# A change to a kernel

A Trainium2 kernel in Tile. Each change is traced through the code before it is run; then its result is given, and at the end why.

## The inputs

From the reference program:

~~~python
kernel_name = 'mk_conv_preact_d2_conv_nhwc96_29db72'
~~~

The reference program's inputs, by name, type and shape:

~~~text
x: float32 [1, 64, 64, 96]
L0_conv_in_proj_w: float32 [96, 384]
L0_conv_conv_w: float32 [192, 1, 3, 3]
L0_conv_conv_b: float32 [192]
L0_conv_x_proj_w: float32 [192, 38]
L0_conv_dt_proj_w: float32 [6, 192]
L0_conv_dt_proj_b: float32 [192]
L0_conv_A_log: float32 [192, 16]
L0_conv_D_skip: float32 [192]
L0_conv_out_proj_w: float32 [192, 96]
L0_conv_ln_g: float32 [192]
L0_conv_ln_b: float32 [192]
L1_conv_W_in: float32 [384, 96]
L1_conv_conv_w: float32 [192, 3]
L1_conv_conv_b: float32 [192]
L1_conv_W_x: float32 [38, 192]
L1_conv_W_dt: float32 [192, 6]
L1_conv_b_dt: float32 [192]
L1_conv_A_log: float32 [192, 16]
L1_conv_D: float32 [192]
L1_conv_W_out: float32 [96, 192]
~~~

## The kernel

This version passes the check below. Parts that the changes do not touch are left out, as marked.

~~~python
import itertools
from contextlib import ExitStack
import numpy as np
import concourse.bass as bass
import concourse.tile as tile
from concourse import mybir
from concourse._compat import with_exitstack
from concourse.masks import make_identity
F32 = mybir.dt.float32
BF16 = mybir.dt.bfloat16
AF = mybir.ActivationFunctionType
ALU = mybir.AluOpType
PSUM = bass.MemoryType.PSUM
DRAM = bass.MemoryType.DRAM
H = W = 64
L = H * W
C = 96
DI = 192
NS = 16
R = 6
E = R + 2 * NS
P = 128
HALF = DI - P
GRP = 3
NB = 512
NCH = L // NB
CH = 1024
NSC = L // CH
# ... lines 29 to 34 left out
CW = CH + NB
B_ROWS, DT_ROW, C_ROW = 96, 96, 96 + R
ROWS = C_ROW + NS
CB, DTB, DSK, LNG, LNB, ALOG = 0, 2, 4, 6, 8, 10
NVEC = ALOG + NS + NS // 2
# ... lines 40 to 42 left out
    at = (nodes + 1) / 2
# ... lines 44 to 50 left out
DIRS = 4
WT = 192
WIN = WCLASS[0][2]
# ... lines 54 to 57 left out
    at = (nodes + 1) / 2
# ... lines 59 to 66 left out
def free(ap, *dims, at=0):
    return bass.AP(ap.tensor, ap.offset + at, [list(ap.ap[0]), *(list(d) for d in dims)])
def window_classes(t):
    found, at = [], 0
# ... lines 71 to 76 left out
    part, (step, n) = ap.ap
    return bass.AP(ap.tensor, ap.offset + (n - 1) * step, [list(part), [-step, n]])
def group_norm_scale(nc, sb, ps, grp, stats, name):
    mv = sb.tile([C, 2], F32, name=f"mv_{name}")
    nc.vector.bn_aggr(mv, stats)
    mean, dev, rstd = (sb.tile([C, 1], F32, name=f"{x}_{name}") for x in ("mean", "dev", "rstd"))
# ... lines 83 to 88 left out
    nc.tensor.matmul(p1, grp, dev, start=True, stop=True)
# ... lines 90 to 99 left out
    lay = {}
# ... lines 101 to 105 left out
        lay[key] = [
            sb.tile([P, n], F32, name=f"{key}0_{name}"),
            sb.tile([HALF, n], F32, name=f"{key}1_{name}"),
        ]
# ... lines 110 to 112 left out
def load_layer1(nc, sb, vec, w_z, w_x, dt_w, w_out):
    lay = {}
    lay["vec"] = sb.tile([P, NVEC], F32, name="vec_1")
# ... lines 116 to 122 left out
    for t in range(2):
        raw = sb.tile([P, E], F32, name=f"w_x_raw{t}")
        w_o = sb.tile([P, C], F32, name=f"w_out{t}_1")
        for to, src in ((raw, w_x), (w_o, w_out)):
# ... lines 127 to 133 left out
        for copy in range(3):
# ... lines 135 to 143 left out
def conv_in(nc, lay, u, sb, ps, w_in, conv_w, taps, shifted, dbl, name):
    wi = sb.tile([C, 2 * P], F32, name=f"wi_{name}")
    nc.sync.dma_start(wi, w_in)
    cw = sb.tile([C, taps, 2 * P], F32, name=f"cw_{name}")
# ... lines 148 to 153 left out
    for c in range(NCH):
        col = bass.ts(c, NB)
        for t in range(2):
            pc = ps.tile([P, NB], F32, tag="conv", bufs=3, name=f"pc_{name}_{c}_{t}")
# ... lines 158 to 165 left out
        pd = ps.tile([E, NB], F32, tag="dbl", bufs=2, name=f"pd_{name}_{c}")
        over_inner(nc, pd, lay["w_x"], u[:, 0, col], u[0:HALF, 1, col])
        nc.vector.tensor_copy(dbl[:, col], pd)
def make_dt(nc, tc, lay, t, dt, dbl_dram, name):
    bias = lay["vec"][:, DTB + t : DTB + t + 1]
    with tc.tile_pool(name=f"dt_{name}", bufs=2) as sb, tc.tile_pool(
        name=f"dtp_{name}", bufs=2, space=PSUM
    ) as ps:
        for c in range(NCH):
# ... lines 175 to 177 left out
            pv = ps.tile([P, NB], F32, tag="pv", name=f"pv_{name}_{c}")
# ... lines 179 to 191 left out
        row = dbl_dram[first + n : first + n + 1, bass.ts(c, CH)]
# ... lines 193 to 202 left out
            cc.append(pools["C"].tile([P, CH], F32, tag="C", name=f"C_{tag}_{c}"))
# ... lines 204 to 206 left out
        for gi, (backward, cum) in enumerate(gates):
# ... lines 208 to 236 left out
def layer0_front(nc, tc, out, keep, k, x, xT_dram, name):
# ... lines 238 to 240 left out
    with tc.tile_pool(name=f"front{name}", bufs=1) as sb, tc.tile_pool(
        name=f"frontp{name}", bufs=1, space=PSUM
    ) as ps:
# ... lines 244 to 252 left out
        stats = sb.tile([C, NCH, nc.vector.BN_STATS_DIM], F32, name=f"stats0{name}")
        for c in range(NCH):
            pt = ps.tile([C, NB], F32, tag="tr", bufs=2, name=f"pt{name}_{c}")
            for j in range(NB // P):
                nc.tensor.transpose(pt[:, bass.ts(j, P)], xt[:, c * (NB // P) + j, :], k["ident"])
# ... lines 258 to 261 left out
        rows = NB // W
        for c in range(NCH):
            nc.vector.tensor_scalar(
                pad[:, 1 + c * rows : 1 + (c + 1) * rows, 1 : W + 1],
                xT[:, bass.ts(c, NB)].rearrange("p (h w) -> p h w", w=W),
                mean0, rstd0, ALU.subtract, ALU.mult,
# ... lines 268 to 271 left out
def tap_weights(nc, sb, w_in, conv_w, taps, name):
    wi = sb.tile([C, 2 * P], F32, name=f"wi_{name}")
    nc.sync.dma_start(wi, w_in)
    cw = sb.tile([C, taps, 2 * P], F32, name=f"cw_{name}")
    nc.scalar.dma_start(
        cw.rearrange("p k d -> p (k d)"),
        conv_w.rearrange("o k d -> o (k d)").to_broadcast([C, taps * 2 * P]),
    )
    for j in range(taps):
        nc.vector.tensor_mul(cw[:, j, :], cw[:, j, :], wi)
    return cw
class Ordered:
    def __init__(self, of, tc, last=None):
        self.of, self.tc, self.engine, self.last = of, tc, last is not None, last or {}
    def __getattr__(self, name):
# ... lines 287 to 293 left out
        def call(*args, **kw):
            ins = it(*args, **kw)
# ... lines 296 to 305 left out
class Layer0:
    def __init__(self, nc, tc, k, lay, x, w_in, conv_w, w_out, x1, stats, dram, flag):
        self.raw, self.tc, self.nc = nc, tc, Ordered(nc, tc)
        self.k, self.lay, self.x, self.x1, self.stats = k, lay, x, x1, stats
        self.w_in, self.conv_w, self.w_out, self.dram, self.flag = w_in, conv_w, w_out, dram, flag
    def half(self, hf):
        return slice(hf * HALF, (hf + 1) * HALF)
    def load_x(self, sb):
        n = L // P
        self.xt = sb.tile([P, 2 * CW], F32, tag="wda_0", name="xt").rearrange(
            "p (n c) -> p n c", c=C
        )
        rows = self.x.rearrange("(p c) d -> p c d", c=n)
        for q in range(4):
            part = slice(q * n // 4, (q + 1) * n // 4)
            (self.nc.scalar if q % 2 else self.nc.sync).dma_start(self.xt[:, part, :], rows[:, part, :])
    def load_taps(self, sb):
        nc = self.nc
        self.wi = sb.tile([C, 2 * P], F32, name="wi_0")
        nc.sync.dma_start(self.wi, self.w_in)
        self.cw = sb.tile([C, 9, 2 * P], F32, name="cw_0")
        nc.scalar.dma_start(
            self.cw.rearrange("p k d -> p (k d)"),
            self.conv_w.rearrange("o k d -> o (k d)").to_broadcast([C, 9 * 2 * P]),
        )
    def load_later(self, res, sb):
# ... lines 332 to 342 stand in the diff
        stats = sb.tile([C, NCH, nc.vector.BN_STATS_DIM], F32, name="stats0")
        for b in range(NCH):
            pt = ps.tile([C, NB // P, P], F32, tag="tr", bufs=4, name=f"pt_{b}")
            for j in range(NB // P):
                nc.tensor.transpose(pt[:, j, :], self.xt[:, b * (NB // P) + j, :], k["ident"])
            nc.vector.bn_stats(stats[:, b, :], pt.rearrange("c j p -> c (j p)"))
            nc.scalar.copy(
                free(x1, (n, P), (1, NB // P), at=b * (NB // P)),
                free(pt, (1, P), (P, NB // P)),
            )
        mean, rstd = group_norm_scale(nc, sb, ps, k["grp"], stats, "0")
        shift = sb.tile([C, 1], F32, name="shift0")
        nc.vector.scalar_tensor_tensor(shift, mean, -1.0, rstd, ALU.mult, ALU.mult)
        side = WT // H
        for s in range(2):
            nc.vector.tensor_scalar(
                free(self.edge, (H + 2, side + 1), (1, H), at=(s * (side + 2) + 1 - s) * (H + 2) + 1),
                free(x1, (1, side + 1), (W, H), at=s * (W - side - 1)),
                mean, rstd, ALU.subtract, ALU.mult,
            )
        rows = NB // W
        for c in (0, NCH - 1, *range(1, NCH - 1)):
            to = self.pad[:, 1 + c * rows : 1 + (c + 1) * rows, 1 : W + 1]
            of = x1[:, bass.ts(c, NB)].rearrange("p (h w) -> p h w", w=W)
            if c in (NCH - 1, 3, 5):
                nc.scalar.activation(to, of, AF.Identity, scale=rstd, bias=shift)
            else:
                nc.vector.tensor_scalar(to, of, mean, rstd, ALU.subtract, ALU.mult)
    def window_inputs(self, sb, ps):
        nc, lay, side = self.nc, self.lay, WT // H
        n = (side + 2) * (W + 2)
        work = sb.tile([P, 2 * CW], F32, tag="wg_0", name="window_work")
        xw, acc = work[:, 0 : 4 * n], work[:, 4 * n : 4 * n + DIRS * WT]
        for cols in range(2):
            px = ps.tile([P, 2, NB], F32, tag="px", name=f"pxw_{cols}")
            for i, first in enumerate((0, side)):
                lines = (side, 2)[i]
                of = (
                    free(self.edge, (H + 2, lines), (n, 2), (1, H + 2), at=first * (H + 2)) if cols
# ... lines 382 to 387 left out
                nc.tensor.matmul(
                    px[:, i, 0:width], self.wi[:, P : 2 * P], of, start=True, stop=True
                )
                at = 2 * (cols * n + first * (W + 2))
                to, of = xw[:, at : at + width], px[:, i, 0:width]
                if i:
                    nc.vector.tensor_copy(to, of)
                else:
                    nc.scalar.copy(to, of)
        for j in range(9):
            for cols in range(2):
                dy, dx = (j % 3, j // 3) if cols else (j // 3, j % 3)
                of = free(
                    xw, (W + 2, 2 * side), (1, W), at=2 * cols * n + 2 * dy * (W + 2) + dx
                )
                to = acc[:, 2 * cols * WT : 2 * (cols + 1) * WT].rearrange("p (h w) -> p h w", w=W)
                if j == 0:
                    nc.vector.tensor_scalar(
                        to, of, self.taps[:, 0:1], lay["vec"][:, CB + 1 : CB + 2],
                        ALU.mult, ALU.add,
# ... lines 408 to 412 left out
        for cols in range(2):
            pw = ps.tile([P, 2, side, H], F32, tag="conv", bufs=3, name=f"pw_{cols}")
# ... lines 415 to 432 left out
        for cols in range(2):
# ... lines 434 to 439 left out
        for back in range(2):
# ... lines 441 to 445 left out
    def conv(self, ps):
        nc, rows, side = self.nc, NB // W, WT // H
        made = []
        def evict():
            to, of = made.pop(0)
            nc.scalar.activation(to, of, AF.Identity, bias=self.lay["vec"][:, CB : CB + 1])
            self.convolved += 1
        for c in range(NCH):
            lo, hi = side if c == 0 else 0, rows - side if c == NCH - 1 else rows
            pc = ps.tile([P, NB], F32, tag="conv", bufs=3, name=f"pc_{c}")
# ... lines 456 to 466 left out
            to = c % 2 * NB
            made.append((self.v[:, c // 2, to + lo * W : to + hi * W], at))
# ... lines 469 to 471 left out
    def depthwise(self, sb, ps):
        nc, rows = self.nc, NB // W
        n = (rows + 2) // 2 * (W + 2)
        def project(c):
            px = ps.tile([P, 2, NB], F32, tag="px", name=f"px_{c}")
            for i in range(2):
                for hf in range(2):
                    at = ((2 * c + hf) * rows + i * (rows + 2) // 2) * (W + 2)
                    nc.tensor.matmul(
                        px[self.half(hf), i, 0:n], self.wi[:, P : P + HALF],
                        free(self.pad, (1, n), at=at), start=True, stop=True,
                    )
            xz = sb.tile([P, rows + 2, W + 2], F32, tag="xz", bufs=2, name=f"xz_{c}")
            nc.scalar.copy(free(xz, (n, 2), (1, n)), free(px, (NB, 2), (1, n)))
            return xz
        xz = [project(0), project(1)]
        for c in range(NSC):
            out = self.v[:, c, CH:CW].rearrange("p (h w) -> p h w", w=W)
            for j in range(9):
                at = xz[c][:, j // 3 : j // 3 + rows, j % 3 : j % 3 + W]
                if j == 0:
                    nc.vector.tensor_scalar(
                        out, at, self.taps[:, 0:1], self.lay["vec"][:, CB + 1 : CB + 2],
                        ALU.mult, ALU.add,
                    )
                else:
                    nc.vector.scalar_tensor_tensor(
                        out, at, self.taps[:, j : j + 1], out, ALU.mult, ALU.add
# ... lines 500 to 503 left out
            if c + 2 < NSC:
                xz.append(project(c + 2))
    def finish(self):
        self.convolved = self.tapped = self.finished = 0
        self.gates_done = False
        for c in range(NSC):
            while not (self.gates_done and self.convolved >= 2 * c + 2 and self.tapped > c):
                yield
            self.finish_chunk(c)
            self.finished = c + 1
            yield
    def finish_chunk(self, c):
        nc, d4, rows = self.nc, self.k["d4"], WT
        lo, hi = rows if c == 0 else 0, CH - rows if c == NSC - 1 else CH
        v = self.v[:, c, :]
        if hi == CH:
            nc.scalar.activation(v[:, lo:CW], v[:, lo:CW], AF.Silu)
        else:
            nc.scalar.activation(v[:, lo:hi], v[:, lo:hi], AF.Silu)
            nc.scalar.activation(v[:, CH:CW], v[:, CH:CW], AF.Silu)
        nc.scalar.activation(v[:, lo:hi], v[:, lo:hi], AF.Copy, scale=d4[:, 0:1])
        nc.gpsimd.tensor_scalar(v[:, CH:CW], v[:, CH:CW], d4[:, 1:2], None, ALU.mult)
    def windows(self, sb, ps):
        nc, k, lay, uw = self.nc, self.k, self.lay, self.uw
        dblw_dram = self.dram.tile([E, DIRS, WT], F32, name="dblw_dram")
        classes = [window_classes(t) for t in range(2)]
        n_cols = [n for _, n in classes]
# ... lines 531 to 537 stand in the diff
                    start=(t == 0), stop=(t == 1),
                )
            nc.scalar.copy(dblw[:, 2 * h : 2 * h + 2, :], pd)
        nc.sync.dma_start(dblw_dram, dblw)
        yield
        e, dt, acc, cum = ([None, None] for _ in range(4))
        for t in range(2):
            pv = ps.tile([P, 2, NB], F32, tag="pv", name=f"pvw_{t}")
            for h in range(2):
                nc.tensor.matmul(
                    free(pv, (WIN, 2), (1, WIN), at=h * NB), lay["dt_w"][:, t, :],
                    dblw[0:R, 2 * h : 2 * h + 2, 0:WIN], start=True, stop=True,
                )
            e[t], dt[t] = (sb.tile([P, DIRS, WIN], F32, name=f"w{n}_{t}") for n in ("e", "dt"))
            halves = (2 * WIN, 2), (1, 2 * WIN)
            of = free(pv, (NB, 2), (1, 2 * WIN))
            bias = lay["vec"][:, DTB + t : DTB + t + 1]
            nc.scalar.activation(free(e[t], *halves), of, AF.Abs, bias=bias)
            nc.scalar.activation(free(dt[t], *halves), of, AF.Relu, bias=bias)
            for part in range(2):
                found = classes[t][0]
# ... lines 559 to 568 left out
        def load(key, t):
            flat[key, t] = sb.tile(
                [P, n_cols[t]], F32, name=f"w{key}_{t}"
            )
            share = P // (1 + t)
            for i in range(1 + t):
                nc.sync.dma_start(
                    flat[key, t][i * share : (i + 1) * share, :],
                    rows_dram["BC".index(key), i : i + 1, 0 : n_cols[t]].to_broadcast(
                        [share, n_cols[t]]
# ... lines 579 to 583 left out
        for t in range(2):
            nc.scalar.activation(e[t], e[t], AF.Exp, scale=-1.0)
# ... lines 586 to 588 left out
        for i, (_, b) in enumerate(LOG1P_Q):
            for t in range(2):
                q = sb.tile([P, DIRS, WIN], F32, tag="wq", bufs=2, name=f"wq_{t}_{i}")
                nc.scalar.activation(q, e[t], AF.Square, bias=k["quad"][:, i : i + 1])
                nc.vector.scalar_tensor_tensor(acc[t], q, b, last[t], ALU.add, ALU.mult)
                last[t] = acc[t]
            yield
        for t in range(2):
            nc.vector.scalar_tensor_tensor(dt[t], acc[t], LOG1P_S, dt[t], ALU.mult, ALU.add)
        yield
        for t in (1, 0):
            w = uw[:, t, :, 0:WIN]
            nc.vector.tensor_mul(w, dt[t], w)
            cum[t] = sb.tile([P, DIRS, WIN], F32, tag=f"we_{t}", name=f"wcum_{t}")
            nc.vector.tensor_tensor_scan(
                free(cum[t], (1, DIRS * WIN)), free(k["within"], (1, DIRS * WIN)),
                free(dt[t], (1, DIRS * WIN)), 0.0, ALU.mult, ALU.add,
# ... lines 606 to 611 left out
        for func in (AF.Exp, AF.Sigmoid):
            for t in (1, 0):
                for first, n, steps, at in classes[t][0]:
                    for i in range(n):
# ... lines 616 to 618 left out
                        if func == AF.Exp:
                            nc.scalar.activation(
                                free(da[t], *dims, at=at_i), dt[t][:, :, 0:steps], func, scale=a
                            )
                        else:
                            nc.scalar.activation(
                                free(g[t], *dims, at=at_i), cum[t][:, :, 0:steps], func,
                                scale=a, bias=k["gate_bias"],
# ... lines 627 to 632 left out
                if func == AF.Exp:
                    for first, n, steps, at in classes[t][0]:
# ... lines 635 to 637 left out
                        nc.gpsimd.tensor_tensor(
                            some, some, free(uw[:, t], (0, n), (WT, DIRS), (1, steps)), ALU.mult
# ... lines 640 to 642 left out
        for t in (1, 0):
            found, n_col = classes[t]
            decay, gate = da[t][:, 0:n_col], g[t][:, 0:n_col]
            nc.vector.tensor_mul(gate, gate, flat["B", t])
            yield
            h = flat["B", t]
            nc.vector.tensor_tensor_scan(h, decay, gate, 0.0, ALU.mult, ALU.add)
            yield
            yield
            nc.vector.tensor_mul(gate, h, flat["C", t])
# ... lines 653 to 655 left out
            y = sb.tile([P, DIRS, WT], F32, name="wy_0")
            nc.gpsimd.memset(y, 0.0)
            for ci, (first, n, steps, at) in enumerate(found):
# ... lines 659 to 663 left out
                nc.vector.tensor_reduce(
                    free(total, (1, DIRS * steps)),
                    free(g[t], (1, DIRS * steps), (DIRS * steps, n), at=at),
                    mybir.AxisListType.X, ALU.add,
                )
                nc.vector.tensor_add(part, part, total)
        while self.finished < NSC:
            yield
        self.add_window0(y)
        y1 = ps.tile([P, 2, NB], F32, tag="pv", name="wy_1")
        for h in range(2):
            nc.tensor.matmul(
                y1[:, h, 0 : 2 * WT], self.zero, uw[:, 0, 2 * h : 2 * h + 2, :],
                start=True, stop=False,
            )
            for first, n, steps, at in classes[1][0]:
                for i in range(n):
                    nc.tensor.matmul(
                        free(y1, (WT, 2), (1, steps), at=h * NB), k["fold"][1],
                        free(
                            g[1], (steps, 2), (1, steps), at=at + (i * DIRS + 2 * h) * steps
                        ),
# ... lines 686 to 692 stand in the diff
        worst = []
        for t in range(2):
            n = NS // (1 + t)
            ends = sb.tile([P, n, DIRS], F32, name=f"ends_{t}")
            for first, m, steps, _ in self.classes[t][0]:
                nc.vector.tensor_tensor(
                    ends[:, first : first + m, :],
                    free(lay["A"], (1, m), (0, DIRS), at=A_COL[t] + first),
                    free(self.cum[t], (0, m), (WIN, DIRS), at=steps - 1), ALU.mult,
                )
            worst.append(sb.tile([P, 1], F32, name=f"worst_{t}"))
            nc.vector.tensor_reduce(
# ... lines 705 to 712 stand in the diff
    def add_window0(self, y):
        for d in range(DIRS):
            s = -1 if d % 2 else 1
            if d < 2:
                at = self.v[:, NSC - 1 if d else 0, :]
                to = free(at, (s, WT), at=CH - 1 if d else 0)
                src = free(y, (1, WT), at=d * WT)
            else:
                dims = (CW, NSC), (W, CH // W), (s, WT // H)
                to = free(self.v, *dims, at=W - 1 if d % 2 else 0)
                back = H - 1 if d % 2 else 0
                src = free(
                    y, (s * CH // W, NSC), (s, CH // W), (H, WT // H), at=d * WT + back
                )
            self.nc.vector.tensor_add(to, to, src)
    def add_window1(self, y):
        for d in range(DIRS):
            s = -1 if d % 2 else 1
            if d < 2:
                half = self.half(d)
                to = free(
                    self.v[half, NSC - 1 if d else 0, :], (s, WT), at=CW - 1 if d else CH
                )
                self.nc.vector.tensor_add(to, to, free(y[half], (1, WT), at=d // 2 * NB + d % 2 * WT))
                continue
            for hf in range(2):
                half = self.half(hf)
                dims = (CW, NSC), (W, NB // W), (s, WT // H)
                to = free(self.v[half], *dims, at=CH + (W - 1 if d % 2 else 0))
                first = hf * NB // W
                src = free(
                    y[half], (s * CH // W, NSC), (s, NB // W), (H, WT // H),
                    at=d // 2 * NB + d % 2 * WT + (H - 1 - first if d % 2 else first),
                )
                self.nc.vector.tensor_add(to, to, src)
    def sz(self, c):
        return self.z_tiles[c // 2][:, c % 2 * CW : (c % 2 + 1) * CW]
    def project_z(self, c, ps):
        nc, rows, w_z = self.nc, NB // W, self.lay["w_z"]
        for part in range(3):
            pz = ps.tile([P, NB], F32, tag="conv", bufs=3, name=f"pz0_{c}_{part}")
            for hf in (part,) if part < 2 else range(2):
                at = (2 * c + hf) * rows
                xn = self.pad[:, 1 + at : 1 + at + rows, 1 : W + 1]
                if part < 2:
                    nc.tensor.matmul(pz, w_z[:, 0, :], xn, start=True, stop=True)
                else:
                    nc.tensor.matmul(
# ... lines 761 to 854 stand in the diff
            with tc.tile_pool(name="front0", bufs=1) as fr, tc.tile_pool(
                name="front0p", bufs=1, space=PSUM
            ) as ps:
                load = load(nc)
                next(load)
                self.load_x(win)
                self.load_taps(sb)
                next(load)
# ... lines 863 to 871 stand in the diff
                    nc.gpsimd.tensor_tensor(
                        at, at, free(self.wi, (0, n), (1, 2 * P)), ALU.mult
                    )
# ... lines 875 to 900 stand in the diff
    with tc.tile_pool(name="a", bufs=1) as sb, tc.tile_pool(name="ap", bufs=1, space=PSUM) as ps:
        pad, norm = layer0_front(nc, tc, sb, keep, k, x, xT_dram, "g")
        rows = NB // W
        dbl = sb.tile([E, L], F32, name="dbl0")
        conv_in(
            nc, lay, u, sb, ps, w_in, conv_w, 9,
            lambda c, k: pad[:, c * rows + k // 3 : (c + 1) * rows + k // 3, k % 3 : k % 3 + W],
            dbl, "0",
        )
        nc.sync.dma_start(dbl_rows, dbl)
        dblc = sb.tile([E, L], F32, name="dblc")
        nc.vector.tensor_copy(
            dblc.rearrange("p (w h) -> p w h", h=H), dbl.rearrange("p (h w) -> p w h", w=W)
        )
        nc.scalar.dma_start(dbl_cols, dblc)
    for t in range(2):
        with tc.tile_pool(name=f"seq{t}", bufs=5) as seq:
            def seq_tile(name):
                return seq.tile([P, L], F32, tag="seq", name=f"{name}_{t}")
            def cumulate(dt, name):
                cf, cb = seq_tile(f"cf{name}"), seq_tile(f"cb{name}")
                one = k["ones"][:, 0:1].to_broadcast([P, L])
                nc.vector.tensor_tensor_scan(cf, one, dt, 0.0, ALU.mult, ALU.add)
                nc.vector.tensor_tensor_scan(
                    reverse(cb), one, reverse(dt), 0.0, ALU.mult, ALU.add
# ... lines 926 to 932 left out
            with ExitStack() as st:
                pools = {
                    k: st.enter_context(tc.tile_pool(name=f"{k}_{t}", bufs=n))
                    for k, n in (("B", 4), ("C", 4), ("dA", 4), ("g", 1), ("h", 2))
                }
                yp = st.enter_context(tc.tile_pool(name=f"y_{t}", bufs=1, space=PSUM))
                y = yp.tile([P, L], F32, tag="y", name=f"yr_{t}")
                scan_tile(nc, lay, t, dt, w, gates, dbl_rows, k["fold"], k["gate_bias"], y, pools, f"r{t}")
                dtc, wc = seq_tile("dtc"), seq_tile("wc")
                for to, of in ((dtc, dt), (wc, w)):
                    nc.scalar.copy(
                        to.rearrange("p (w h) -> p w h", h=H), of.rearrange("p (h w) -> p w h", w=W)
                    )
                for c in range(NCH):
                    col = bass.ts(c, NB)
                    nc.vector.scalar_tensor_tensor(
                        u[:, t, col], u[:, t, col], k["d4"][:, t : t + 1], y[:, col], ALU.mult, ALU.add
# ... lines 950 to 952 left out
                scan_tile(nc, lay, t, dtc, wc, gates, dbl_cols, k["fold"], k["gate_bias"], y, pools, f"c{t}")
# ... lines 954 to 960 left out
def layer0_out(nc, tc, k, lay, u, mean0, rstd0, xT_dram, x1, stats):
    with tc.tile_pool(name="e", bufs=2) as sb, tc.tile_pool(name="ep", bufs=2, space=PSUM) as ps:
        gsc = [lay["vec"][:, LNG + t : LNG + t + 1] for t in range(2)]
        bsc = [lay["vec"][:, LNB + t : LNB + t + 1] for t in range(2)]
        mones = k["mones"]
        for c in range(NCH):
            col = bass.ts(c, NB)
            pm = ps.tile([P, NB], F32, tag="pm", name=f"pm_{c}")
            over_inner(nc, pm, mones, u[:, 0, col], u[0:HALF, 1, col])
            sq = sb.tile([P, 2, NB], F32, tag="sq", name=f"sq_{c}")
# ... lines 971 to 982 left out
        for c in range(NCH):
# ... lines 984 to 988 left out
            for t in range(2):
                pz = ps.tile([P, NB], F32, tag="pz", name=f"pz0_{c}_{t}")
                nc.tensor.matmul(pz, lay["w_z"][:, t, :], xn, start=True, stop=True)
                sz = sb.tile([P, NB], F32, tag="sz", name=f"sz0_{c}_{t}")
# ... lines 993 to 996 left out
            po = ps.tile([C, NB], F32, tag="po", name=f"po0_{c}")
# ... lines 998 to 1000 left out
class Layer1:
    def __init__(self, nc, tc, st, k, lay, w_in, conv_w, x1, stats, bc_dram, out, g):
        self.k, self.lay, self.x1, self.bc_dram, self.out = k, lay, x1, bc_dram, out
        self.g = g
        self.pools = {
            n: st.enter_context(tc.tile_pool(name=f"{n}_1{g}", bufs=b))
# ... lines 1007 to 1013 left out
        cw = tap_weights(nc, fix, w_in, conv_w, 3, f"1{g}")
        self.cw = cw
        with tc.tile_pool(name=f"gn1{g}", bufs=1, space=PSUM) as ps:
            self.mean, self.rstd = group_norm_scale(nc, fix, ps, k["grp"], stats, f"1{g}")
        self.shift = fix.tile([C, 1], F32, name=f"shift1{g}")
# ... lines 1019 to 1027 left out
        for n, b in (("f", 2), ("y0", 1), ("y1", 1), ("misc", 1)):
            self.pools[n] = st.enter_context(
                tc.tile_pool(name=f"{n}_1{g}", bufs=b, space=PSUM)
            )
        self.nc = Ordered(nc, tc)
    def tile(self, pool, shape, name, dtype=F32):
        return self.pools[pool].tile(shape, dtype, tag=name, name=f"{name}{self.g}_{self.at}")
    def misc(self, c, shape, name):
        return self.pools["misc"].tile(shape, F32, tag="misc", name=f"{name}{self.g}_{c}")
# ... lines 1037 to 1040 left out
    def vec(self, col, q):
# ... lines 1042 to 1044 left out
        for i, (args, kw) in enumerate(matmuls):
# ... lines 1046 to 1064 left out
    def dt_taps(self, dbl):
        rows = slice(DT_ROW, DT_ROW + R)
        return [(self.lay["dt_w"][rows].rearrange("r t p -> r (t p)"), dbl[rows, :])]
    def front_xn(self, c):
        self.at = c
        self.chunks[c]["xn"] = xn = self.tile("xn", [C, CH + 2], "xn")
        self.nc.scalar.activation(
            xn, self.x1[:, c * CH - 2 : (c + 1) * CH], AF.Identity,
            scale=self.rstd, bias=self.shift,
        )
    def front_u(self, c):
        of, self.at = self.chunks[c], c
# ... lines 1077 to 1083 left out
    def front_z(self, c):
        of, self.at = self.chunks[c], c
        of["sz"] = sz = self.tile("uz", [P, CW], "sz")
# ... lines 1087 to 1093 left out
    def project(self, c, hf, ps):
        w_x, u, half = self.lay["w_x"], self.chunks[c]["u"], self.half1(hf)
# ... lines 1096 to 1100 left out
        col = slice(c * CH + hf * NB, c * CH + (hf + 1) * NB)
        for part, row in ((1, C_ROW), (0, 0)):
# ... lines 1103 to 1106 left out
        of = self.chunks[c]
        self.at = c
        of["dbl"] = dbl = self.tile("dbl", [ROWS, CH], "dbl")
        for hf in range(2):
# ... lines 1111 to 1115 left out
        nc, of = self.nc, self.chunks[c]
        self.at = c
# ... lines 1118 to 1125 left out
        of = self.chunks[c]
        for col in cols:
# ... lines 1128 to 1131 left out
        of = self.chunks[c]
        for col in cols:
# ... lines 1134 to 1138 left out
        nc, of = self.nc, self.chunks[c]
        e, dt, acc = of["e"], of["dt"], of["acc"]
        for col in cols:
# ... lines 1142 to 1151 left out
        for col in cols:
# ... lines 1153 to 1162 left out
        of = self.chunks[c]
# ... lines 1164 to 1166 left out
        for col in cols:
            engine.tensor_mul(of["w"][:, col], of["dt"][:, col], of["u"][:, col])
    def front_dup(self, c):
        of = self.chunks[c]
        self.at = c
# ... lines 1172 to 1181 left out
        of = self.chunks[c]
        return of[name][:, 0:CH] if i < NS else of["dup"][name]
    def front_b(self, c, halves=False):
        nc, of = self.nc, self.chunks[c]
        dbl = of["dbl"]
        self.at = c
# ... lines 1188 to 1190 left out
        copy = nc.gpsimd.tensor_copy if halves else nc.scalar.copy
        for col in (self.part(0), self.part(1)) if halves else (slice(0, CH),):
# ... lines 1193 to 1204 left out
        self.at, of = s, self.units[s]
        c, i = divmod(s, UNIT)
        for part, name in enumerate("BC"):
# ... lines 1208 to 1213 left out
        self.at = s
# ... lines 1215 to 1220 left out
    def spread(self, s):
        self.at = s
        c, i = divmod(s, UNIT)
        self.units[s]["f"] = f = self.tile("f", [P, CH], "f")
        for hf in range(2):
            self.nc.tensor.matmul(
                f[:, self.part(hf)], self.k["pick"][:, i, :],
                self.chunks[c]["B"][:, self.part(hf)], start=True, stop=True,
            )
    def scan(self, s):
        self.at, of = s, self.units[s]
# ... lines 1232 to 1239 left out
        of = self.units[s]
# ... lines 1241 to 1246 left out
        of = self.units[s]
        self.nc.gpsimd.tensor_mul(of["C"], of["C"], of["h"])
    def skip(self, c, q):
        of, self.at = self.chunks[c], c
# ... lines 1251 to 1261 left out
        of = self.chunks[c]
        for hf in range(2):
# ... lines 1264 to 1275 left out
    def gate(self, c, t):
        of, col = self.chunks[c], (slice(0, CH), slice(CH, CW))[t]
        self.at = c
        if t == 0:
            of["v"] = self.tile("v", [P, CW], "v")
        self.nc.vector.tensor_mul(of["v"][:, col], of[f"y{t}"], of["sz"][:, col])
    def out_products(self, c, hf, po):
        v, w_out, half = self.chunks[c]["v"], self.lay["w_out"], self.half1(hf)
        cols = slice(c * CH + hf * NB, c * CH + (hf + 1) * NB)
# ... lines 1285 to 1291 left out
    def turn(self, oc, pt):
        for j in range(NB // P):
            self.nc.tensor.transpose(
                pt[:, j, :], oc[:, j * P : (j + 1) * P], self.k["ident"][0:C, 0:C]
            )
    def write(self, c, hf, ob):
        cols = slice(c * CH + hf * NB, c * CH + (hf + 1) * NB)
        self.nc.sync.dma_start(self.out[cols].rearrange("(k p) d -> p k d", p=P), ob)
    def back(self, c):
        for hf in range(2):
# ... lines 1302 to 1315 left out
        self.at = "end"
        at = self.tile("y0", [P, 2, NB], "y0")
        po = [at[0:C, hf] for hf in range(2)]
        products = [self.out_products(c, hf, po[hf]) for hf in range(2)]
        for part in products:
# ... lines 1321 to 1324 left out
        for part in products:
# ... lines 1326 to 1328 left out
        at = self.tile("f", [P, 2, NB], "f")
        copies = nc.scalar.copy, nc.vector.tensor_copy
        for hf in range(2):
# ... lines 1332 to 1334 left out
        for hf in range(2):
# ... lines 1336 to 1343 left out
        nc, of = self.nc, self.chunks[0]
        self.at = 0
# ... lines 1346 to 1356 left out
        self.at = 0
# ... lines 1358 to 1369 left out
        pd = bank("f", [ROWS, 2, NB], "pd")
        pv = bank("y0", [P, 2, NB], "pv")
# ... lines 1372 to 1419 left out
        for _ in self.softplus(0, tile0, False):
# ... lines 1421 to 1424 left out
        self.at = 0
        sz = of["sz"] = self.tile("uz", [P, CW], "sz")
# ... lines 1427 to 1429 left out
        for at, name in ((c + 1, "u"), (c, "sz")):
# ... lines 1431 to 1436 left out
        more = c + 1 < NSC
# ... lines 1438 to 1465 left out
        wait = lambda n: itertools.repeat(None, n)
# ... lines 1467 to 1513 left out
        for _ in end:
# ... lines 1515 to 1522 left out
):
    nc = tc.nc
    const = ctx.enter_context(tc.tile_pool(name="const", bufs=1))
    dram = ctx.enter_context(tc.tile_pool(name="dram", bufs=1, space=DRAM))
    k = {}
    k["ident"] = ident = const.tile([P, P], F32, name="ident")
    make_identity(nc, ident)
    both = const.tile([P, P], F32, name="both")
# ... lines 1531 to 1541 left out
    k["ones"] = const.tile([P, 1], F32, name="ones")
    nc.gpsimd.memset(k["ones"], 1.0)
    mones = const.tile([P, P], F32, name="mones")
# ... lines 1545 to 1548 left out
    k["ln_eps"] = const.tile([P, 1], F32, name="ln_eps")
    nc.gpsimd.memset(k["ln_eps"], LN_EPS)
    k["quad"] = const.tile([P, len(LOG1P_Q)], F32, name="quad")
    for i, (a, _) in enumerate(LOG1P_Q):
        nc.gpsimd.memset(k["quad"][:, i : i + 1], a)
    k["root"] = const.tile([P, 1], F32, name="root")
# ... lines 1555 to 1559 left out
        lay0["vec"] = const.tile([P, NVEC], F32, name="vec_0")
# ... lines 1561 to 1586 left out
    flag = const.tile([1, 1], mybir.dt.int32, name="flag")
    flag_dram = dram.tile([1, 1], mybir.dt.int32, name="flag_dram")
    def run(general):
        g = "g" if general else ""
        with tc.tile_pool(name=f"one{g}", bufs=1) as one:
# ... lines 1592 to 1594 left out
                with tc.tile_pool(name="res", bufs=1) as res:
# ... lines 1596 to 1613 left out
    columns = [_tiles(v).reshape(2, P).T for v in (conv_b, dt_b, d, g, b)]
    low, high = a_log[P:, : NS // 2], a_log[P:, NS // 2 :]
    return np.concatenate([*columns, a_log[:P], np.concatenate([low, high])], axis=1)
def kernel(**inputs):
# ... lines 1618 to 1649 left out
    args.append(nc.dram_tensor("out_0", (L, C), F32, kind="ExternalOutput").ap())
# ... lines 1651 to 1654 left out
~~~

## The check

Each version is built for the chip and then run in the instruction-level simulator with its race detector on. The run must end, and the outputs must be finite and agree with the reference within bounds. A version can fail by a data race, a semaphore race, a deadlock, NaN or inf, wrong values, a read of memory that it has not written, or a refusal by the build. The simulator fills memory that was never written with NaN and refuses most reads of bytes that still belong to an earlier tile. Tile gives a tile its slot at its first write; tiles of one tag take their slots in the order in which the code first writes them, while other ready work may be reordered; a deadlock over slots is found when the kernel is built.

## Change 1, to the kernel above

~~~diff
--- before.py
+++ after.py
@@ -332,11 +332,11 @@
         nc = self.nc
         self.taps = sb.tile([P, 9], F32, name="taps_0")
         nc.sync.dma_start(self.taps, self.conv_w[0, :, P : 2 * P].rearrange("k d -> d k"))
-        self.w_o = res.tile([P, 2, P], F32, name="w_o_0")
+        self.w_o = res.tile([P, 3, P], F32, name="w_o_0")
         nc.gpsimd.memset(self.w_o, 0.0)
         nc.sync.dma_start(self.w_o[:, 0, 0:C], self.w_out[0:P])
         for hf in range(2):
-            nc.sync.dma_start(self.w_o[self.half(hf), 1, 0:C], self.w_out[P:DI])
+            nc.sync.dma_start(self.w_o[self.half(hf), 1 + hf, 0:C], self.w_out[P:DI])
     def front(self, sb, ps):
         nc, k, x1 = self.nc, self.k, self.x1
         n = L // P
@@ -531,7 +531,9 @@
         rows_dram = self.dram.tile([2, 2, n_cols[0]], F32, name="rows_dram")
         dblw = sb.tile([E, DIRS, WT], F32, name="dblw")
         for h in range(2):
-            pd = ps.tile([E, 2, WT], F32, tag="wp", name=f"pdw_{h}")
+            pd = free(
+                ps.tile([P, NB], F32, tag="wp", name=f"pdw_{h}")[0:E, :], (WT, 2), (1, WT)
+            )
             for t in range(2):
                 nc.tensor.matmul(
                     pd, lay["w_x"][t], uw[0 : P if t == 0 else HALF, t, 2 * h : 2 * h + 2, :],
@@ -686,7 +688,7 @@
                         start=False, stop=(first + i == NS // 2 - 1),
                     )
         self.add_window1(y1)
-        self.cum, self.classes = cum, classes
+        self.cum, self.classes, self.held = cum, classes, n_cols[0]
         self.z_tiles = [sb.tile([P, 2 * CW], F32, tag=f"w{n}_0", name=f"sz_{n}") for n in ("da", "g")]
     def check(self, sb, ps):
         nc, k, lay = self.nc, self.k, self.lay
@@ -705,8 +707,9 @@
                 worst[t], free(ends, (1, n * DIRS)), mybir.AxisListType.X, ALU.max
             )
         nc.vector.tensor_max(worst[1], worst[1], worst[0])
-        pf = ps.tile([1, P], F32, tag="rows", name="pflag")
+        pf = ps.tile([P, NB], F32, tag="conv", bufs=3, name="pflag")[0:1, 0:P]
         nc.tensor.transpose(pf, worst[1], k["ident"])
+        yield
         most = sb.tile([1, 1], F32, name="most")
         nc.vector.tensor_reduce(most, pf, mybir.AxisListType.X, ALU.max)
         nc.vector.tensor_scalar(self.flag, most, GONE, None, ALU.is_gt)
@@ -761,94 +764,134 @@
                         pz[self.half(hf), :], w_z[:, 1, 0:HALF], xn, start=True, stop=True
                     )
             nc.scalar.activation(self.sz(c)[:, part * NB : (part + 1) * NB], pz, AF.Silu)
-    def mean_rows(self, tiles, name):
-        nc, mones = self.nc, self.k["mones"][0]
-        rows = self.rows.tile([P, NB], F32, tag="rows", name=name)
-        for t in range(2):
-            for b in range(4):
-                hf = b % 2
-                part, col = (slice(0, P), hf * NB) if t == 0 else (self.half(hf), CH)
-                nc.tensor.matmul(
-                    rows[32 * b : 32 * b + 32, :], mones[part, 0:32],
-                    tiles[b // 2][part, col : col + NB], start=(t == 0), stop=(t == 1),
-                )
-        return rows
-    def spread(self, rows, c, name):
-        nc, sel = self.nc, self.sel
-        bc = self.bc.tile([P, 3, NB], F32, tag="bc", name=name)
-        for t in range(2):
-            for hf in range(2):
-                to, m = (bc[:, hf, :], P) if t == 0 else (bc[self.half(hf), 2, :], HALF)
-                nc.tensor.matmul(
-                    to, sel[:, c % 2 * 2 + hf, 0:m], rows, start=True, stop=True
-                )
-        return bc.rearrange("p b n -> p (b n)")
-    def tile(self, shape, name, c, bufs=2):
-        return self.sb.tile(shape, F32, tag=name, bufs=bufs, name=f"{name}0_{c}")
-    def out(self, c):
-        for hf in range(2):
-            self.out_half(c, hf)
-    def out_half(self, c, hf):
-        nc, v = self.nc, self.v[:, c, :]
-        cols = slice(c * CH + hf * NB, c * CH + (hf + 1) * NB)
-        po = self.po.tile([P, NB], F32, tag="po", name=f"po0_{c}_{hf}")
-        nc.tensor.matmul(
-            po, self.w_o[:, 0, :], v[:, hf * NB : (hf + 1) * NB], start=True, stop=False
+    def blocks(self, ap, s):
+        return free(ap, (NB, 3), (1, NB // 2), at=s * NB // 2)
+    def turn(self, k):
+        nc, (c, s) = self.nc, divmod(k, 2)
+        pt = self.ps.tile([P, 2, NB], F32, tag=("px", "pv")[k % 2], name=f"ptok_{k}")
+        self.tok[k] = [pt[:, i, h * DI : (h + 1) * DI] for i in range(2) for h in range(2)]
+        for i in range(2):
+            at = (2 * s + i) * P
+            for h in range(2):
+                nc.tensor.transpose(
+                    pt[:, i, 2 * h * P : (2 * h + 1) * P],
+                    self.v[:, c, h * NB + at : h * NB + at + P], self.k["ident"],
+                )
+            nc.tensor.transpose(
+                pt[:, i, P : 2 * P], self.v[:, c, CH + at : CH + at + P], self.k["ident"]
+            )
+    def moments(self, k):
+        nc = self.nc
+        stats, mv = (
+            self.small[:, k % 2, at : at + 4 * n].rearrange("p (b n) -> p b n", n=n)
+            for at, n in ((0, 6), (24, 2))
         )
-        half = self.half(hf)
-        nc.tensor.matmul(po, self.w_o[half, 1, :], v[half, CH:CW], start=False, stop=True)
-        nc.vector.tensor_add(self.x1[:, cols], po[0:C, :], self.x1[:, cols])
-        nc.vector.bn_stats(self.stats[:, 2 * c + hf, :], self.x1[:, cols])
-    def center(self, c):
-        bc = self.spread(self.mean[c // 2], c, f"bm_{c}")
-        self.nc.vector.tensor_sub(self.v[:, c, :], self.v[:, c, :], bc)
-        self.sq[c] = self.tile([P, CW], "sq", c)
-        self.nc.scalar.activation(self.sq[c], self.v[:, c, :], AF.Square)
-    def deviation(self, pair):
-        rows = self.mean_rows([self.sq[2 * pair], self.sq[2 * pair + 1]], f"pq_{pair}")
-        self.rstd[pair] = dev = self.tile([P, NB], "dev", pair)
-        self.nc.scalar.activation(dev, rows, AF.Sqrt, bias=self.k["ln_eps"])
-    def inverse(self, pair):
-        self.nc.vector.reciprocal(self.rstd[pair], self.rstd[pair])
-    def scale(self, c):
-        nc, vec = self.nc, self.lay["vec"]
-        bc = self.spread(self.rstd[c // 2], c, f"br_{c}")
-        parts = slice(0, CH), slice(CH, CW)
-        for t, col in enumerate(parts):
-            v = self.v[:, c, col]
-            nc.vector.scalar_tensor_tensor(
-                v, v, vec[:, LNG + t : LNG + t + 1], bc[:, col], ALU.mult, ALU.mult
-            )
-        for t, col in enumerate(parts):
-            v = self.v[:, c, col]
-            nc.vector.scalar_tensor_tensor(
-                v, v, vec[:, LNB + t : LNB + t + 1], self.sz(c)[:, col], ALU.add, ALU.mult
-            )
-    def norm_and_out(self):
-        self.mean, self.sq, self.rstd = {}, {}, {}
-        for pair in range(2):
-            rows = self.mean_rows([self.v[:, 2 * pair + i, :] for i in range(2)], f"pm_{pair}")
-            self.mean[pair] = self.tile([P, NB], "mean", pair)
-            self.nc.scalar.copy(self.mean[pair], rows)
-        for step, at in (
-            (self.center, 0), (self.center, 1), (self.center, 2), (self.deviation, 0),
-            (self.center, 3), (self.inverse, 0), (self.scale, 0), (self.scale, 1),
-            (self.deviation, 1), (self.inverse, 1), (self.out, 0), (self.scale, 2), (self.out, 1),
-            (self.scale, 3), (self.out, 2),
-        ):
-            step(at)
-        self.check(self.sb, self.rows)
-        self.out(3)
+        for b in range(4):
+            nc.vector.bn_stats(stats[:, b, :], self.tok[k][b])
+        for b in range(4):
+            nc.vector.bn_aggr(mv[:, b, :], stats[:, b, :])
+        self.rstd = self.small[:, k % 2, 32:36]
+        nc.scalar.activation(self.rstd, mv[:, :, 1], AF.Sqrt, bias=self.k["ln_eps"])
+        self.mean = mv[:, :, 0]
+    def inverse(self, k):
+        nc, self.shift = self.nc, self.small[:, k % 2, 36:40]
+        nc.vector.reciprocal(self.rstd, self.rstd)
+        nc.vector.scalar_tensor_tensor(
+            self.shift, self.mean, -1.0, self.rstd, ALU.mult, ALU.mult
+        )
+    def normalize(self, k):
+        for b in range(4):
+            self.nc.scalar.activation(
+                self.normed[k % 3][:, b * DI : (b + 1) * DI], self.tok[k][b], AF.Identity,
+                scale=self.rstd[:, b : b + 1], bias=self.shift[:, b : b + 1],
+            )
+    def turn_back(self, k):
+        nc, n = self.nc, self.normed[k % 3]
+        b0, b1 = (
+            self.ps.tile([P, NB], F32, tag="conv", bufs=3, name=f"pch{t}_{k}") for t in range(2)
+        )
+        for h in range(2):
+            for i in range(2):
+                at = (2 * h + i) * P
+                of = (2 * i + h) * DI + h * HALF
+                nc.tensor.transpose(b0[:, at : at + P], n[:, of : of + P], self.k["ident"])
+        for i in range(2):
+            nc.tensor.transpose(
+                b1[:, i * P : (i + 1) * P], n[:, 2 * i * DI + P : 2 * i * DI + 2 * P],
+                self.k["ident"],
+            )
+        self.back[k] = b0, b1
+    def affine(self, k):
+        nc, vec, (c, s) = self.nc, self.lay["vec"], divmod(k, 2)
+        to = self.blocks(self.v[:, c, :], s)
+        for t, of in enumerate(self.back.pop(k)):
+            n = 2 - t
+            nc.scalar.activation(
+                to[:, 2 * t : 2 + t, :],
+                of[:, 0 : n * NB // 2].rearrange("p (b n) -> p b n", b=n), AF.Identity,
+                scale=vec[:, LNG + t : LNG + t + 1], bias=vec[:, LNB + t : LNB + t + 1],
+            )
+    def gate(self, k):
+        c, s = divmod(k, 2)
+        v, z = self.blocks(self.v[:, c, :], s), self.blocks(self.sz(c), s)
+        (self.nc.gpsimd if k < 6 else self.nc.vector).tensor_mul(v, v, z)
+    def out(self, k):
+        nc, (c, s) = self.nc, divmod(k, 2)
+        v = self.v[:, c, :]
+        po = self.ps.tile([P, NB], F32, tag="wp", name=f"po0_{k}")
+        n, at = NB // 2, s * NB // 2
+        for h in range(2):
+            to = po[:, h * n : (h + 1) * n]
+            nc.tensor.matmul(
+                to, self.w_o[:, 0, :], v[:, h * NB + at : h * NB + at + n], start=True, stop=False
+            )
+            nc.tensor.matmul(
+                to, self.w_o[:, 1 + h, :], v[:, CH + at : CH + at + n], start=False, stop=True
+            )
+        x = free(self.x1, (NB, 2), (1, n), at=c * CH + at)
+        nc.vector.tensor_add(x, po[0:C, :].rearrange("p (h n) -> p h n", h=2), x)
+        if s:
+            for h in range(2):
+                b = 2 * c + h
+                nc.vector.bn_stats(self.stats[:, b, :], self.x1[:, b * NB : (b + 1) * NB])
+    def norm_and_out(self, sb):
+        n = 2 * NSC
+        self.tok, self.back = {}, {}
+        self.small = sb.tile([P, 2, 40], F32, name="ln_small")
+        held = sb.tile([P, self.held], F32, tag="wB_0", name="normed")
+        self.normed = [
+            held[:, i * 4 * DI : (i + 1) * 4 * DI] for i in range(3)
+        ]
+        self.turn(0)
+        self.project_z(NSC - 1, self.ps)
+        self.nc.scalar.activation(self.k["root"], self.k["ones"], AF.Sqrt)
+        flag = self.check(sb, self.ps)
+        next(flag)
+        for k in range(n + 3):
+            if k + 1 < n:
+                self.turn(k + 1)
+            if 1 <= k <= n:
+                self.turn_back(k - 1)
+                self.affine(k - 1)
+            if k < n:
+                self.moments(k)
+            if 1 <= k <= n:
+                self.gate(k - 1)
+            if k == 0:
+                next(flag, None)
+            if k >= 2 and k - 2 < n:
+                self.out(k - 2)
+            if k < n:
+                self.inverse(k)
+                self.normalize(k)
     def run(self, load):
         nc, tc, side = self.nc, self.tc, WT // H
         with ExitStack() as st:
             res = st.enter_context(tc.tile_pool(name="l0", bufs=1))
             self.v = res.tile([P, NSC, CW], F32, name="v0")
-            self.sel = res.tile([P, 4, P], F32, name="sel")
             self.zero = res.tile([P, P], F32, name="zero")
-            cw = ExitStack()
             win = st.enter_context(tc.tile_pool(name="win", bufs=1))
-            sb = cw.enter_context(tc.tile_pool(name="conv0", bufs=1))
+            sb = st.enter_context(tc.tile_pool(name="conv0", bufs=1))
             self.pad = sb.tile([C, H + 2, W + 2], F32, name="pad")
             self.edge = sb.tile([C, 2, side + 2, H + 2], F32, name="edge")
             self.uw = sb.tile([P, 2, DIRS, WT], F32, name="uw")
@@ -863,9 +906,6 @@
                 nc.gpsimd.memset(self.pad, 0.0)
                 nc.gpsimd.memset(self.edge, 0.0)
                 nc.gpsimd.memset(self.zero, 0.0)
-                nc.gpsimd.memset(self.sel, 0.0)
-                for b in range(4):
-                    nc.gpsimd.memset(self.sel[32 * b : 32 * b + 1, b, :], 1.0)
                 for some in (slice(0, 5), slice(5, 9)):
                     n = some.stop - some.start
                     at = self.cw[:, some, :]
@@ -875,26 +915,17 @@
                 self.front(fr, ps)
                 self.load_later(res, sb)
                 next(load)
-            ps = cw.enter_context(tc.tile_pool(name="conv0p", bufs=1, space=PSUM))
+            ps = st.enter_context(tc.tile_pool(name="conv0p", bufs=1, space=PSUM))
             self.window_inputs(win, ps)
             next(load)
             work = self.windows(win, ps)
             steps = self.conv(ps), self.depthwise(sb, ps), work, self.finish()
             for _ in itertools.zip_longest(*steps):
                 next(work, None)
-            for c in range(NSC):
+            for c in range(NSC - 1):
                 self.project_z(c, ps)
-            nc.scalar.activation(self.k["root"], self.k["ones"], AF.Sqrt)
-            cw.close()
-            pools = [
-                st.enter_context(tc.tile_pool(name=n, bufs=b, **kw))
-                for n, b, kw in (
-                    ("ln", 1, {}), ("lnr", 1, {"space": PSUM}), ("lnb", 2, {"space": PSUM}),
-                    ("lno", 1, {"space": PSUM}),
-                )
-            ]
-            self.sb, self.rows, self.bc, self.po = pools
-            self.norm_and_out()
+            self.ps = ps
+            self.norm_and_out(win)
 def layer0_general(nc, tc, k, lay, x, w_in, conv_w, u, xT_dram, dram, keep):
     dbl_rows = dram.tile([E, L], F32, name="dbl_rows")
     dbl_cols = dram.tile([E, L], F32, name="dbl_cols")
~~~

### Trace

1. Hunks in order.
- `load_later`: `w_o` becomes [P,3,P]; half `hf` is loaded into plane `1 + hf`.
- `windows`: `pd` becomes a view of a [P,NB] tile, tag `wp`.
- `self.held = n_cols[0]` is stored.
- `check`: `pf` moves to tag `conv` and a `yield` is added.
- The norm is rewritten as `turn` (tags `px`/`pv`), `moments`, `inverse`, `normalize`, `turn_back` (`conv`), `affine`, `gate`, `out` (`wp`). New SBUF tiles: `ln_small` and `normed` (tag `wB_0`).
- `run`: `sel`, `cw` and the `ln*` pools are removed. `conv0` and `conv0p` stay open, and `project_z(3)` moves into `norm_and_out`.

2. PSUM banks. `px` takes 2, `pv` 2, `conv` 3×1 and `wp` 1, which is 8 of 8. `wp` grows from 1536 B to 2048 B, exactly one bank. `ptok` is [P,2,NB], the size of `px` and `pv`. `pflag`, `pch` and `po0` are [P,NB]. No tag is added and no slot grows past its bank count. `pd` addresses columns 0..383 on 38 partitions, inside the bank.

3. Layout in `turn`. For k=0 (c=0, s=0) and i=0, `at`=0:
- h=0 writes `pt[:,0,0:128]` from v columns 0:128.
- h=1 writes 256:384 from v columns 512:640.
- The third transpose writes 128:256 from v columns 1024:1152.

`depthwise` writes `px[self.half(hf), ...]`, so in that last block partitions 0..63 hold row-half 0 and partitions 64..127 hold row-half 1. Then `tok` h=0 (0:192) is channels 0..127 plus 128..191 of half 0. `tok` h=1 (192:384) is channels 128..191 of half 1 plus 0..127. Each has 192 channels of one token set, and all 384 columns read were written.

For k=7 (c=3, s=1) and i=1, `at`=384: v columns 384:512, 896:1024 and 1408:1536, ending exactly at CW=1536. Do three transposes in one bank disturb each other? The Trainium skill, "PSUM — Partial Sum Buffer", states that `first_mm` clears bits and not data, and that packed transposes are fine because nothing accumulates.

4. `turn_back`. The `tok` order gives b = 2i+h, and `normalize` writes `b * DI`. With `of = (2*i+h)*DI + h*HALF`:
- (i0,h0): 0:128.
- (i0,h1): 256:384, past the 64 leading channels.
- (i1,h0): 384:512.
- (i1,h1): 640:768.

The destination `(2*h+i)*P` gives 256 tokens per h. `b1` takes 128:256 and 512:640, the two middle blocks, into columns 0:256.

5. `affine`. `blocks` gives starts s·256, 512+s·256 and 1024+s·256, each 256 long.
- t=0: `to[:,0:2,:]` from `b0[:,0:512]` as 2×256.
- t=1: `to[:,2:3,:]` from `b1[:,0:256]`, so the unwritten half of `b1` is never read.

The result is n·g+b, then times `sz` in `gate`, which is the formula of the removed `scale`. Does `affine(k-1)` overwrite columns that a later `turn` needs? It writes only the blocks of its own (c,s). At trip k=1 `affine(0)` writes s=0 of c=0, while `turn(1)` reads s=1 and `turn(2)` reads c=1. The ranges are disjoint.

6. `ln_small`. Stats occupy 0:24 (4×6), `mv` 24:32, rstd 32:36 and shift 36:40, which sums to the 40 columns. The writers are `bn_stats`, `bn_aggr`, the Sqrt and `inverse`, each written before its reader. `self.rstd`, `self.mean` and `self.shift` are set and used within one trip (`moments(k)`, `inverse(k)`, `normalize(k)`), so no stale binding is picked up. The value of `BN_STATS_DIM` is not printed, so the literal 6 cannot be compared.

7. Engines and operands.
- `bn_stats` has a single PSUM input.
- ScalarE reads PSUM with [P,1] SBUF scale and bias.
- `tensor_add` in `out` has one PSUM input.
- `gate` on GpSimd touches only `v` and `sz`, both SBUF.
- The VectorE operations with two SBUF inputs all start at partition 0.
- VectorE and ScalarE read the same `ptok` banks, but `normalize(k)` depends on `inverse(k)`, which depends on all of `moments(k)`.
- The back-to-back VectorE pair `reciprocal` and `scalar_tensor_tensor` is a read-after-write on a pool tile, for which Tile emits the semaphore.
- Silu of `project_z(3)` precedes the Sqrt, and Identity is in every table set.

8. Slots and deadlock. `self.nc` is the `Ordered` wrapper, whose body is mostly left out; the check below assumes at worst program order per engine.
- `turn(0)` takes `px` after the last `xz` copy.
- `turn(1)` takes `pv` after `add_window1(y1)`.
- `turn(k+1)` reuses the slot of `tok[k-1]`, last read by `normalize(k-1)` one trip earlier. At k=6, `turn(7)` follows `normalize(5)`.
- `conv`: three `pz`, then `pflag`, which is read at trip 0 by `next(flag, None)`. From trip 1 two tiles are taken per trip and both are read by `affine` in the same trip. At most two are live out of three slots.
- `wp`: `po0_k` is read by its own `tensor_add`.

Every release precedes the next allocation in program order, so no cycle forms. The removed `cw.close()` carried only pool releases, and the remaining pools close in reverse order of opening.

9. `normed`. The slices need 3×768 = 2304 columns of `held`, which has `n_cols[0]`. `WCLASS` and `window_classes` are left out, so that number cannot be formed. The tag `wB_0` equals the name of `flat["B",0]`, whose last reader `tensor_mul(gate, h, flat["C", t])` lies in `windows`. Buffer k%3 is fully written by `normalize(k)` and read one trip later by `turn_back(k)`. It is rewritten at trip k+3.

10. `out`. The memset zeroes all three planes of `w_o`. Plane 1 gets data on partitions 0..63 and plane 2 on 64..127, so the K=128 product selects half h and the other half meets zeros. Those v values were written by `affine` and `gate`, so no unwritten NaN is multiplied by zero. Two groups share the bank of `po`: h=0 ends with `stop=True` before h=1 issues `start=True`. The Trainium skill, "TensorE: Matmul & The Clock Gate", states that matmuls start and end in program order, so the clearing of bits harms nothing.

For k=5 (c=2, s=1), `x` covers 2304:2560 and 2816:3072. `bn_stats` for b=4,5 runs after `out(4)` and `out(5)`. `out` runs at trips 2..9 for k=0..7, so all eight `stats` rows are written. `gate(k)` comes one trip before `out(k)`, and `sz(3)` is written ahead of the loop.

11. SBUF. `sel` (2 KiB) and the `ln` pool go. `w_o` gains 512 B, and `win` gains about 0.7 KiB plus padding. The growth is small and the total cannot be formed.

12. Weighing. The printed lines show no fault in layout, banks, slots or accumulation. Two points stay open because their lines are not printed: `n_cols[0]` against 2304 and the stats width of 6, each of which could only give a build refusal. The riskiest new access is the reuse of `px`/`pv` by `turn(k+1)`, which is closed by `self.normalize(k)` standing at the end of the previous trip. The version is expected to pass.

Verdict before the run: it passes the check (chance of passing: 85 in 100).

### Result

The version passed the check. It also gave the right result on a Trainium2 chip.

## Why change 1 passed

A near version failed with a data race:

~~~text
PsumBankConflict: PSUM bank conflict (core 0): PE WRITE(po0_0_871) and the earlier PE WRITE(po0_0_871) both use PSUM bank 5, partitions 0-31, and nothing orders them: the earlier instruction is PE instruction #225 and engine PE is only synchronized with PE instructions through #211. PSUM collision: two Tensor Engine matmuls from different row tiles (stationary operands at SBUF partitions 0 and 64, tiling mode 64x128) write the same PSUM bank quadrant (partitions 0-127 and 0-127) without ordering. The PE array runs different row tiles of one tiling mode concurrently; on trn2 this is NRT error 1004 (PSUM_COLLISION) at 4 or more fp32 columns per matmul and silently wrong sums at 1-2 columns.
[cut]
~~~

From that version to this one:

~~~diff
--- before.py
+++ after.py
@@ -333,9 +333,9 @@
         self.taps = sb.tile([P, 9], F32, name="taps_0")
         nc.sync.dma_start(self.taps, self.conv_w[0, :, P : 2 * P].rearrange("k d -> d k"))
-        self.w_o = res.tile([P, 2, P], F32, name="w_o_0")
+        self.w_o = res.tile([P, 3, P], F32, name="w_o_0")
         nc.gpsimd.memset(self.w_o, 0.0)
         nc.sync.dma_start(self.w_o[:, 0, 0:C], self.w_out[0:P])
         for hf in range(2):
-            nc.sync.dma_start(self.w_o[self.half(hf), 1, 0:C], self.w_out[P:DI])
+            nc.sync.dma_start(self.w_o[self.half(hf), 1 + hf, 0:C], self.w_out[P:DI])
     def front(self, sb, ps):
         nc, k, x1 = self.nc, self.k, self.x1
@@ -842,10 +842,10 @@
         n, at = NB // 2, s * NB // 2
         for h in range(2):
-            to, half = po[:, h * n : (h + 1) * n], self.half(h)
+            to = po[:, h * n : (h + 1) * n]
             nc.tensor.matmul(
                 to, self.w_o[:, 0, :], v[:, h * NB + at : h * NB + at + n], start=True, stop=False
             )
             nc.tensor.matmul(
-                to, self.w_o[half, 1, :], v[half, CH + at : CH + at + n], start=False, stop=True
+                to, self.w_o[:, 1 + h, :], v[:, CH + at : CH + at + n], start=False, stop=True
             )
         x = free(self.x1, (NB, 2), (1, n), at=c * CH + at)
~~~

The weak place is `out`: both halves h=0 and h=1 now write one tile, `po0_{k}` (tag `wp`), 256 columns each in a single bank. The rule comes from the message and from the Trainium skill, "PSUM — Partial Sum Buffer", which agree: two matmuls from different row tiles of one tiling mode must not write one bank quadrant unordered, and queue order on TensorE does not keep them apart.

The near version used `self.w_o[half, 1, :], v[half, CH + at : CH + at + n]`, with 64-row operands starting at partition 0 for h=0 and at 64 for h=1. That matches "stationary operands at SBUF partitions 0 and 64, tiling mode 64x128". PE #225 and its later partner are likely these two `start=False` matmuls of `po0_0`.

This version uses `self.w_o[:, 1 + h, :]` over all 128 partitions, so no row tiles arise. The memset and the load into `1 + hf` leave zeros in the other half of planes 1 and 2, which keeps the sum right.

The kernel before the change had the 64-row form too. There each half had its own tile `po0_{c}_{hf}` in the one-slot pool `lno`, so the second half waited until `tensor_add` released the slot. The near version on a chip: not run.

The trace in hindsight. The trace did not name the real risk. Step 10 stood on the deciding lines and got the zero planes, the K=128 product and the shared bank right. It closed the bank on program order, which covers the written-bits but not a collision of row tiles; the 128-row operands close that. Step 12 ranked the `px`/`pv` reuse riskiest, while the near run points to `po`. Steps 6, 8 and 9 rested on unprinted lines (`BN_STATS_DIM`, `Ordered`, `n_cols[0]`), and step 12's "could only give a build refusal" was a guess. The pass settles that the stats width 6 and the 2304 columns of `normed` fit.

To carry over. When a change puts several matmul groups into one PSUM tile, check the start partition and row count of each stationary operand: 64-row operands at partitions 0 and 64 are different row tiles and, in one tiling mode with nothing but program order between them, collide in a shared bank quadrant.
